# A change to a kernel

A Trainium2 kernel in Tile for eight cores. Each change is traced through the code before it is run; then its result is given, and at the end why.

## The inputs

From the reference program:

~~~python
kernel_name = 'mk_perceiver_d1_seqx_r4_b5b664'
~~~

The reference program's inputs, by name, type and shape, before any split over the cores:

~~~text
x: bfloat16 [64, 64, 256]
ctx_768: bfloat16 [64, 256, 192]
L0_xattn_Wq: bfloat16 [256, 512]
L0_xattn_Wk: bfloat16 [192, 512]
L0_xattn_Wv: bfloat16 [192, 512]
L0_xattn_Wo: bfloat16 [512, 256]
L0_xattn_bo: bfloat16 [256]
L0_attn_Wq: bfloat16 [256, 256]
L0_attn_bq: bfloat16 [256]
L0_attn_Wk: bfloat16 [256, 256]
L0_attn_bk: bfloat16 [256]
L0_attn_Wv: bfloat16 [256, 256]
L0_attn_bv: bfloat16 [256]
L0_attn_Wo: bfloat16 [256, 256]
L0_attn_bo: bfloat16 [256]
L0_attn_rw: bfloat16 [16, 16, 64]
L0_ffn_router_w: bfloat16 [256, 8]
L0_ffn_w_in: bfloat16 [8, 256, 256]
L0_ffn_b_in: bfloat16 [8, 256]
L0_ffn_w_out: bfloat16 [8, 256, 256]
L0_ffn_b_out: bfloat16 [8, 256]
~~~

## The kernel

This version passes the check below. Lines that stand in the diff are not repeated here, as marked.

~~~python
import concourse.bass as bass
import concourse.tile as tile
from concourse import libnrt, mybir
F32 = mybir.dt.float32
BF16 = mybir.dt.bfloat16
ALU = mybir.AluOpType
ACTF = mybir.ActivationFunctionType
# ... lines 8 to 14 stand in the diff
    return {"x": (_CORES, None, None), "ctx_768": (_CORES, None, None)}
def kernel(tc, ins, outs):
    nc = tc.nc
    out = outs[0]
    V, S, G, P, D = nc.vector, nc.scalar, nc.gpsimd, nc.tensor, nc.sync
    with (
        tc.sbuf_pool(name="const", bufs=1) as cst,
        tc.sbuf_pool(name="work", bufs=2) as wk,
# ... lines 23 to 64 stand in the diff
        D.dma_start(out=bin_b[:], in_=ins["L0_ffn_b_in"][:, :].rearrange("e (m p) -> p e m", p=128), allow_slow_non_contiguous=True)
        bout = cst.tile([8, 256], BF16, name="bout")
# ... lines 67 to 298 stand in the diff
                                 qp[:, pr % 4, pr // 4, tt * 128 + bb * 64 : tt * 128 + bb * 64 + 64], kvbd[t][:, bb, pr, :],
                                 start=True, stop=True)
                nv = n_ps[:, 0:272].rearrange("p (h e) -> p h e", h=16)
                rn = wk.tile([128, 16], F32, tag="rn", name="rn")
                V.tensor_scalar(out=rn[:], in0=nv[:, :, 16], scalar1=1e-6, scalar2=None, op0=ALU.add)
# ... lines 304 to 370 stand in the diff
            for arm in tc.SwitchCoreId([ET.Pool, ET.SP], n=128):
                rank = arm.logical % 8
                root = libnrt.PhysicalAddress.from_phys(
                    libnrt.logical_to_physical_core_id(arm.logical - rank, 0))
                if rank:
                    mask = libnrt.get_dma_mask_from_physical(arm.pa.phys, root.phys)
                    for t in range(NT):
                        cc.remote_dma(gath[:, t, rank - 1, :], osb[t][:], remote_sem=cc.sems[t],
                                      pid=root.pnc, routing_id=root.rid, dma_engine_mask=mask)
                else:
                    cc.wait_entry_barrier(synchronizes=[gath[:]])
                    for t in range(NT):
                        n = 0
                        for r in range(1, 8):
                            src = libnrt.logical_to_physical_core_id(arm.logical + r, 0)
                            n += libnrt.get_dma_mask_from_physical(src, root.phys).bit_count()
                        cc.wait_inc(cc.sems[t], n, acquire=[gath[:, t]])
                        D.dma_start(out=outv[t][:, 0, :], in_=osb[t][:])
                        D.dma_start(out=outv[t][:, 1:8, :], in_=gath[:, t])
~~~

## The check

Each version is built for the chip and then run in the instruction-level simulator with its race detector on. The run must end, and the outputs must be finite and agree with the reference within bounds. A version can fail by a data race, a semaphore race, a deadlock, NaN or inf, wrong values, a read of memory that it has not written, or a refusal by the build. The simulator fills memory that was never written with NaN and refuses most reads of bytes that still belong to an earlier tile. Tile gives a tile its slot at its first write; tiles of one tag take their slots in the order in which the code first writes them, while other ready work may be reordered; a deadlock over slots is found when the kernel is built. The race detector takes semaphore waits and drains, with what follows from them, as order. Queue order serves between TensorE's matmuls and transposes, except in the row-tile case below; on another engine it does not order a compute instruction's write after an earlier compute instruction's read, whatever the distance. It also counts as data races, when nothing orders them, two engines on one PSUM bank and 32-partition quadrant, reads included; two matmuls from different row tiles of one tiling mode into one bank and quadrant; and two Pool instructions in which different Q7 cores both read or both write the same 16 partitions, the cores being counted from each operand's start partition. A wait on an engine's compute instruction covers its earlier compute instructions. Most reads of SBUF or PSUM bytes last written under another tensor's name are refused, padding included.

## Change 1, to the kernel above

~~~diff
--- before.py
+++ after.py
@@ -8,7 +8,6 @@
 AX = mybir.AxisListType
 ET = mybir.EngineType
 _CORES = ("core_a", "core_b", "hbm")
-NB = 8
 NT = 4
 BIG = -3.0e38
 def input_shard_spec():
@@ -23,42 +22,45 @@
         tc.sbuf_pool(name="keep", bufs=1) as kp_,
         tc.psum_pool(name="ps", bufs=2) as ps,
     ):
+        ctx = cst.tile([128, 8, 2, 192], BF16, name="ctx")
+        ctxv = ins["ctx_768"][:, :, :].rearrange("b (p u) c -> p b u c", u=2)
         x_sb = cst.tile([128, NT, 256], BF16, name="x_sb")
-        D.dma_start(out=x_sb[:], in_=ins["x"][:, :, :].rearrange("(t b) i d -> (b i) t d", t=NT))
+        xv = ins["x"][:, :, :].rearrange("(t b) i d -> (b i) t d", t=NT)
         wk_sb = cst.tile([128, 2, 512], BF16, name="wk_sb")
-        D.dma_start(out=wk_sb[:, 0, :], in_=ins["L0_xattn_Wk"][0:128, :])
-        D.dma_start(out=wk_sb[:, 1, :], in_=ins["L0_xattn_Wk"][64:192, :])
+        wv_sb = cst.tile([128, 2, 512], BF16, name="wv_sb")
         wq_sb = cst.tile([128, 2, 512], BF16, name="wq_sb")
+        D.dma_start(out=ctx[:, 0:2], in_=ctxv[:, 0:2])
+        S.dma_start(out=x_sb[:, 0:2], in_=xv[:, 0:2])
+        for ab in range(2):
+            D.dma_start(out=wk_sb[:, ab, :], in_=ins["L0_xattn_Wk"][64 * ab : 64 * ab + 128, :])
         S.dma_start(out=wq_sb[:], in_=ins["L0_xattn_Wq"][:, :].rearrange("(k p) e -> p k e", p=128))
-        ctx = cst.tile([128, 16, 194], BF16, name="ctx")
-        ctxv = ins["ctx_768"][:, :, :].rearrange("b (u p) c -> p (b u) c", p=128)
-        for i in range(4):
-            eng = S if i % 2 else D
-            eng.dma_start(out=ctx[:, 4 * i : 4 * i + 4, 0:192], in_=ctxv[:, 4 * i : 4 * i + 4, :])
-        wvl = cst.tile([128, 8, 65], BF16, name="wvl")
-        wvh = cst.tile([65, 8, 65], BF16, name="wvh")
-        G.memset(wvl[:, :, 64:65], 0.0)
-        G.memset(wvh[:], 0.0)
-        G.memset(wvh[64:65, :, 64:65], 1.0)
-        G.memset(ctx[:, :, 192:194], 1.0)
-        wv = ins["L0_xattn_Wv"]
-        D.dma_start(out=wvl[:, :, 0:64], in_=wv[0:128, :].rearrange("c (h d) -> c h d", h=8))
-        D.dma_start(out=wvh[0:64, :, 0:64], in_=wv[128:192, :].rearrange("c (h d) -> c h d", h=8))
+        for ab in range(2):
+            S.dma_start(out=wv_sb[:, ab, :], in_=ins["L0_xattn_Wv"][64 * ab : 64 * ab + 128, :])
+        D.dma_start(out=ctx[:, 2:4], in_=ctxv[:, 2:4])
+        D.dma_start(out=x_sb[:, 2:4], in_=xv[:, 2:4])
+        D.dma_start(out=ctx[:, 4:8], in_=ctxv[:, 4:8])
         wo_sb = cst.tile([128, 4, 256], BF16, name="wo_sb")
         D.dma_start(out=wo_sb[:], in_=ins["L0_xattn_Wo"][:, :].rearrange("(k p) e -> p k e", p=128))
         bc = {}
-        for nm in ("L0_xattn_bo", "L0_attn_bo", "L0_attn_bv"):
+        def bcast(nm):
             bc[nm] = cst.tile([128, 256], BF16, name="bc_" + nm)
             D.dma_start(out=bc[nm][:], in_=ins[nm][:].unsqueeze(0).to_broadcast([128, 256]))
         lw = {}
-        for nm in ("Wq", "Wk", "Wv", "Wo"):
+        def load_lw(nm):
             lw[nm] = cst.tile([128, 2, 256], BF16, name="l" + nm)
             D.dma_start(out=lw[nm][:], in_=ins["L0_attn_" + nm][:, :].rearrange("(k p) e -> p k e", p=128))
+        bcast("L0_xattn_bo")
+        rw_sb = cst.tile([128, 2, 64], BF16, name="rw_sb")
+        D.dma_start(out=rw_sb[:], in_=ins["L0_attn_rw"][:, :, :].rearrange("(m h) d f -> (h d) m f", m=2))
         lb = cst.tile([128, 2, 2], BF16, name="lb")
         for i, nm in enumerate(("bq", "bk")):
             D.dma_start(out=lb[:, i, :], in_=ins["L0_attn_" + nm][:].rearrange("(m p) -> p m", p=128), allow_slow_non_contiguous=True)
-        rw_sb = cst.tile([128, 2, 64], BF16, name="rw_sb")
-        D.dma_start(out=rw_sb[:], in_=ins["L0_attn_rw"][:, :, :].rearrange("(m h) d f -> (h d) m f", m=2))
+        load_lw("Wq")
+        load_lw("Wk")
+        load_lw("Wv")
+        bcast("L0_attn_bv")
+        load_lw("Wo")
+        bcast("L0_attn_bo")
         rt_sb = cst.tile([128, 2, 8], BF16, name="rt_sb")
         D.dma_start(out=rt_sb[:], in_=ins["L0_ffn_router_w"][:, :].rearrange("(k p) e -> p k e", p=128))
         bin_b = cst.tile([128, 8, 2], BF16, name="bin_b")
@@ -67,232 +69,224 @@
         D.dma_start(out=bout[:], in_=ins["L0_ffn_b_out"][:, :])
         win = cst.tile([128, 8, 2, 256], BF16, name="win")
         wout = cst.tile([128, 8, 2, 256], BF16, name="wout")
-        for i in range(4):
-            D.dma_start(out=win[:, 2 * i : 2 * i + 2], in_=ins["L0_ffn_w_in"][2 * i : 2 * i + 2, :, :].rearrange("e (k p) h -> p e k h", p=128))
-        for i in range(4):
-            D.dma_start(out=wout[:, 2 * i : 2 * i + 2], in_=ins["L0_ffn_w_out"][2 * i : 2 * i + 2, :, :].rearrange("e (k p) h -> p e k h", p=128))
+        for i in range(2):
+            D.dma_start(out=win[:, 4 * i : 4 * i + 4], in_=ins["L0_ffn_w_in"][4 * i : 4 * i + 4, :, :].rearrange("e (k p) h -> p e k h", p=128))
+            D.dma_start(out=wout[:, 4 * i : 4 * i + 4], in_=ins["L0_ffn_w_out"][4 * i : 4 * i + 4, :, :].rearrange("e (k p) h -> p e k h", p=128))
         ident = cst.tile([128, 128], BF16, name="ident")
-        G.memset(ident[:], 0.0)
+        V.memset(ident[:], 0.0)
         G.affine_select(out=ident[:], in_=ident[:], compare_op=ALU.not_equal, fill=1.0, base=0,
                         pattern=[[-1, 128]], channel_multiplier=1)
         mhalf = cst.tile([128, NT], F32, name="mhalf")
-        G.memset(mhalf[:], -0.5)
-        sel = cst.tile([8, 8, 128], BF16, name="sel")
-        G.memset(sel[:], 0.0)
-        G.affine_select(out=sel[:], in_=sel[:], compare_op=ALU.not_equal, fill=1.0, base=0,
-                        pattern=[[-1, 8], [0, 128]], channel_multiplier=1)
-        par = cst.tile([128, 2], F32, name="par")
-        idv = ident[:].rearrange("p (a two d) -> p two a d", two=2, d=16)
-        for hh in range(2):
-            V.tensor_reduce(out=par[:, hh : hh + 1], in_=idv[:, hh], axis=AX.XY, op=ALU.add)
-        rwbd = cst.tile([128, 2, 128], BF16, name="rwbd")
-        for hh in range(2):
-            V.tensor_scalar(out=rwbd[:, :, hh * 64 : hh * 64 + 64], in0=rw_sb[:], scalar1=par[:, hh : hh + 1],
-                            scalar2=None, op0=ALU.mult)
-        lbf = cst.tile([128, 2, 2], F32, name="lbf")
-        G.tensor_copy(lbf[:], lb[:])
-        binf = cst.tile([128, 8, 2], F32, name="binf")
-        G.tensor_copy(binf[:], bin_b[:])
+        V.memset(mhalf[:], -0.5)
+        v_sb = cst.tile([128, 16, 8, 65], BF16, name="v_sb")
+        V.memset(v_sb[:, :, :, 64:65], 1.0)
         vext, kvbd = [], []
         for t in range(NT):
             v_ = cst.tile([128, 16, 17], BF16, name=f"vext{t}")
-            G.memset(v_[:, :, 16:17], 1.0)
+            V.memset(v_[:, :, 16:17], 1.0)
             vext.append(v_)
             k_ = cst.tile([128, 2, 8, 34], BF16, name=f"kvbd{t}")
-            G.memset(k_[:], 0.0)
+            V.memset(k_[:], 0.0)
             kvbd.append(k_)
         m8 = []
         for t in range(NT):
             a = cst.tile([128, 8], F32, name=f"m8_{t}")
-            G.memset(a[:, 2:8], BIG)
+            V.memset(a[:, 2:8], BIG)
             b = cst.tile([128, 14], F32, name=f"lgx{t}")
-            G.memset(b[:, 8:14], BIG)
+            V.memset(b[:, 8:14], BIG)
             m8.append((a, b))
-        xb = kp_.tile([128, NT, 256], F32, name="xb")
-        for t in range(NT):
-            G.tensor_tensor(out=xb[:, t, :], in0=x_sb[:, t, :], in1=bc["L0_xattn_bo"][:], op=ALU.add)
-        def layernorm(dst, src, t):
-            st = wk.tile([128, 6], F32, tag="st", name="st", bufs=4)
-            mv = wk.tile([128, 2], F32, tag="mv", name="mv", bufs=4)
-            rs = wk.tile([128, 1], F32, tag="rs", name="rs", bufs=4)
-            V.bn_stats(out=st[:], in_=src)
-            V.bn_aggr(out=mv[:], in_=st[:])
-            V.tensor_scalar(out=rs[:], in0=mv[:, 1:2], scalar1=1e-5, scalar2=None, op0=ALU.add)
-            G.tensor_tensor(out=rs[:], in0=rs[:], in1=mhalf[:, 0:1], op=ALU.pow)
-            V.tensor_scalar(out=dst, in0=src, scalar1=mv[:, 0:1], scalar2=rs[:], op0=ALU.subtract, op1=ALU.mult)
-        def one(name="m", dt=F32, cols=512, parts=128):
-            return ps.tile([128, cols], dt, tag="one", name=name, bufs=4)
-        def big(name="b"):
-            return ps.tile([128, 2, 512], F32, tag="big", name=name, bufs=2)
-        def transposes(dst, pieces, evac):
-            tp = one("tp", BF16, 1024)
-            for i, a in enumerate(pieces):
-                P.transpose(tp[:, i * 128 : i * 128 + 128], a, ident[:])
-            evac(dst, tp[:, 0 : 128 * len(pieces)])
-        ctxT = cst.tile([128, 2, 2048], BF16, name="ctxT")
-        wkT = cst.tile([128, 4, 2, 128], BF16, name="wkT")
-        wkh = cst.tile([128, 4, 128], BF16, name="wkh")
-        G.memset(wkh[:], 0.0)
-        for ab in range(2):
-            tp = one("tpw", BF16, 1024)
-            for pr in range(4):
-                P.transpose(tp[:, pr * 128 : pr * 128 + 128], wk_sb[:, ab, pr * 128 : pr * 128 + 128], ident[:])
-            tv = tp[:, 0:512].rearrange("p (r c) -> p r c", r=4)
-            S.copy(wkT[:, :, ab, :], tv)
-        G.tensor_copy(wkh[0:64, :, 64:128], wkT[0:64, :, 1, 64:128])
-        G.tensor_copy(wkh[64:128, :, 0:64], wkT[64:128, :, 0, 0:64])
-        xnT = kp_.tile([128, 2, 512], BF16, name="xnT")
-        for t in range(NT):
-            xn = wk.tile([128, 256], BF16, tag="xn", name="xn")
-            layernorm(xn[:], x_sb[:, t, :], t)
-            tp = one("tpx", BF16, 1024)
+        sel = cst.tile([8, 8, 128], BF16, name="sel")
+        V.memset(sel[:], 0.0)
+        def late_constants():
+            G.affine_select(out=sel[:], in_=sel[:], compare_op=ALU.not_equal, fill=1.0, base=0,
+                            pattern=[[-1, 8], [0, 128]], channel_multiplier=1)
+            idv = ident[:].rearrange("p (a two d) -> p two a d", two=2, d=16)
+            par = cst.tile([128, 2], F32, name="par")
+            for hh in range(2):
+                V.tensor_reduce(out=par[:, hh : hh + 1], in_=idv[:, hh], axis=AX.XY, op=ALU.add)
+                V.tensor_scalar(out=rwbd[:, :, hh * 64 : hh * 64 + 64], in0=rw_sb[:], scalar1=par[:, hh : hh + 1],
+                                scalar2=None, op0=ALU.mult)
+            G.tensor_copy(lbf[:], lb[:])
+            G.tensor_copy(binf[:], bin_b[:])
+        rwbd = cst.tile([128, 2, 128], BF16, name="rwbd")
+        lbf = cst.tile([128, 2, 2], F32, name="lbf")
+        binf = cst.tile([128, 8, 2], F32, name="binf")
+        def bank(name, dt=F32, tag="m"):
+            return ps.tile([128, 512 if dt is F32 else 1024], dt, tag=tag, name=name, bufs=7 if tag == "m" else 1)
+        def layernorm(src, n):
+            mv = wk.tile([128, n, 2], F32, tag=f"mv{n}", name="mv", bufs=4)
+            rs = wk.tile([128, n], F32, tag=f"rs{n}", name="rs", bufs=4)
+            for i, s in enumerate(src):
+                st = wk.tile([128, 6], F32, tag="st", name="st", bufs=4)
+                V.bn_stats(out=st[:], in_=s)
+                V.bn_aggr(out=mv[:, i, :], in_=st[:])
+            V.tensor_scalar(out=rs[:], in0=mv[:, :, 1], scalar1=1e-5, scalar2=None, op0=ALU.add)
+            G.tensor_tensor(out=rs[:], in0=rs[:], in1=mhalf[:, 0:n], op=ALU.pow)
+            res = []
+            for i, s in enumerate(src):
+                xn = wk.tile([128, 256], BF16, tag="xn", name="xn", bufs=4)
+                V.tensor_scalar(out=xn[:], in0=s, scalar1=mv[:, i, 0:1], scalar2=rs[:, i : i + 1], op0=ALU.subtract, op1=ALU.mult)
+                res.append(xn)
+            return res
+        def turn(dst, xn, copy):
+            tp = bank("tpx", BF16)
             for k in range(2):
                 P.transpose(tp[:, k * 128 : k * 128 + 128], xn[:, k * 128 : k * 128 + 128], ident[:])
-            V.tensor_copy(xnT[:, :, t * 128 : t * 128 + 128], tp[:, 0:256].rearrange("p (k c) -> p k c", k=2))
-        for i in range(4):
+            copy(dst, tp[:, 0:256].rearrange("p (k c) -> p k c", k=2))
+        ctxT = cst.tile([128, NT, 2, 512], BF16, name="ctxT")
+        kT = cst.tile([128, NT, 4, 512], BF16, name="kT")
+        def context(t):
+            tp = bank("tpc", BF16)
             for ab in range(2):
-                tp = one("tpc", BF16, 1024)
                 for u in range(4):
-                    P.transpose(tp[:, u * 128 : u * 128 + 128], ctx[:, 4 * i + u, ab * 64 : ab * 64 + 128], ident[:])
-                V.tensor_copy(ctxT[:, ab, i * 512 : i * 512 + 512], tp[:, 0:512])
+                    P.transpose(tp[:, ab * 512 + u * 128 : ab * 512 + u * 128 + 128],
+                                ctx[:, 2 * t + u // 2, u % 2, ab * 64 : ab * 64 + 128], ident[:])
+            V.tensor_copy(ctxT[:, t].rearrange("p a j -> p (a j)"), tp[:])
+            A, B = ctxT[:, t, 0, :], ctxT[:, t, 1, :]
+            for g in range(2):
+                pe_, po_ = bank("k_ps"), bank("k_ps")
+                ce, co = slice(256 * g, 256 * g + 128), slice(256 * g + 128, 256 * g + 256)
+                P.matmul(pe_[:], wk_sb[:, 0, ce], A, start=True, stop=False)
+                P.matmul(po_[:], wk_sb[:, 1, co], B, start=True, stop=False)
+                P.matmul(pe_[:], wk_sb[64:128, 1, ce], B[64:128], start=False, stop=True)
+                P.matmul(po_[:], wk_sb[0:64, 0, co], A[0:64], start=False, stop=True)
+                S.copy(kT[:, t, 2 * g, :], pe_[:])
+                S.copy(kT[:, t, 2 * g + 1, :], po_[:])
+            for g in range(2):
+                pe_, po_ = bank("v_ps"), bank("v_ps")
+                je, jo = slice(256 * g, 256 * g + 128), slice(256 * g + 128, 256 * g + 256)
+                P.matmul(pe_[:], A[:, je], wv_sb[:, 0, :], start=True, stop=False)
+                P.matmul(po_[:], B[:, jo], wv_sb[:, 1, :], start=True, stop=False)
+                P.matmul(pe_[:], B[64:128, je], wv_sb[64:128, 1, :], start=False, stop=True)
+                P.matmul(po_[:], A[0:64, jo], wv_sb[0:64, 0, :], start=False, stop=True)
+                V.tensor_copy(v_sb[:, 4 * t + 2 * g, :, 0:64], pe_[:].rearrange("p (h d) -> p h d", h=8))
+                V.tensor_copy(v_sb[:, 4 * t + 2 * g + 1, :, 0:64], po_[:].rearrange("p (h d) -> p h d", h=8))
+        xnT = kp_.tile([128, 2, 512], BF16, name="xnT")
         qT = kp_.tile([128, 4, 512], BF16, name="qT")
-        qA = kp_.tile([128, 2, 4, 512], BF16, name="qA")
-        qH = kp_.tile([128, 4, 512], BF16, name="qH")
-        for pr in range(4):
-            q_ps = one("q")
-            for k in range(2):
-                P.matmul(q_ps[:], wq_sb[:, k, pr * 128 : pr * 128 + 128], xnT[:, k, :], start=(k == 0), stop=(k == 1))
-            S.copy(qT[:, pr, :], q_ps[:])
-            for hh in range(2):
-                r = slice(hh * 64, hh * 64 + 64)
-                l_ps = one("ql")
-                P.matmul(l_ps[:], wkT[r, pr, hh, :], qT[r, pr, :], start=True, stop=True)
-                (V.tensor_copy if hh else S.copy)(qA[:, hh, pr, :], l_ps[:])
-            h_ps = one("qh")
-            P.matmul(h_ps[:], wkh[:, pr, :], qT[:, pr, :], start=True, stop=True)
-            V.tensor_copy(qH[:, pr, :], h_ps[:])
+        xb = kp_.tile([128, NT, 256], F32, name="xb")
+        def queries(hf):
+            hs = slice(256 * hf, 256 * hf + 256)
+            xns = layernorm([x_sb[:, 2 * hf + i, :] for i in range(2)], 2)
+            for i in range(2):
+                c = hf * 256 + i * 128
+                turn(xnT[:, :, c : c + 128], xns[i], V.tensor_copy)
+            for g in range(2):
+                q_ps = bank("q")
+                for pr in range(2):
+                    for k in range(2):
+                        e0 = (2 * g + pr) * 128
+                        P.matmul(q_ps[:, pr * 256 : pr * 256 + 256], wq_sb[:, k, e0 : e0 + 128], xnT[:, k, hs], start=(k == 0), stop=(k == 1))
+                S.copy(qT[:, 2 * g : 2 * g + 2, hs], q_ps[:].rearrange("p (r c) -> p r c", r=2))
+        def residual(hf):
+            for i in range(2):
+                t = 2 * hf + i
+                G.tensor_tensor(out=xb[:, t, :], in0=x_sb[:, t, :], in1=bc["L0_xattn_bo"][:], op=ALU.add)
         x1 = kp_.tile([128, NT, 256], F32, name="x1")
         x1b = kp_.tile([128, NT, 256], F32, name="x1b")
         xn2T = kp_.tile([128, 2, 512], BF16, name="xn2T")
         den_all = kp_.tile([128, NT, 8], F32, name="den_all")
-        for t in range(NT):
-            ulo = wk.tile([128, 2, 2, 4, 64], BF16, tag="ulo", name="ulo")
-            ulo = wk.tile([128, 8, 128], BF16, tag="ulo", name="ulo")
-            uhi = wk.tile([65, 8, 128], BF16, tag="uhi", name="uhi")
+        def xattn(t):
+            p = []
             for bb in range(2):
-                b = 2 * t + bb
-                s_ps = big("s")
-                tok = slice(b * 64, b * 64 + 64)
+                tok = slice(t * 128 + bb * 64, t * 128 + bb * 64 + 64)
+                sp = [bank("s_ps"), bank("s_ps")]
+                p_sb = wk.tile([128, 2, 2, 4, 64], BF16, tag="p", name="p_sb", bufs=4)
+                for u in range(2):
+                    j0 = bb * 256 + u * 128
+                    for pr in range(4):
+                        for hh in range(2):
+                            r = slice(hh * 64, hh * 64 + 64)
+                            c0 = (u * 4 + pr) * 64
+                            P.matmul(sp[hh][:, c0 : c0 + 64], kT[r, t, pr, j0 : j0 + 128], qT[r, pr, tok],
+                                     start=True, stop=True, skip_group_check=True)
                 for hh in range(2):
-                    for jt in range(2):
-                        j0 = b * 256 + jt * 128
-                        P.matmul(s_ps[:, hh, jt * 256 : jt * 256 + 256], ctxT[:, hh, j0 : j0 + 128], qA[:, hh, :, tok],
-                                 start=(jt == 0), stop=False, skip_group_check=True)
-                for jt in range(2):
-                    j0 = b * 256 + jt * 128
-                    for hh in range(2):
-                        r = slice(64, 128) if hh == 0 else slice(0, 64)
-                        P.matmul(s_ps[:, hh, jt * 256 : jt * 256 + 256], ctxT[r, 1 - hh, j0 : j0 + 128], qH[r, :, tok],
-                                 start=False, stop=(jt == 1), skip_group_check=True)
-                p_sb = wk.tile([128, 2, 4, 2, 64], BF16, tag="p", name="p_sb", bufs=3)
-                S.activation(p_sb[:].rearrange("p j r h i -> p h j r i"),
-                             s_ps[:].rearrange("p h (j r i) -> p h j r i", j=2, r=4), ACTF.Exp, scale=0.125)
-                lo_ps = one("ulo_ps")
-                hi_ps = one("uhi_ps")
-                for jt in range(2):
-                    rhs = p_sb[:, jt].rearrange("p r h i -> p (r h i)")
-                    P.matmul(lo_ps[:], ctx[:, 2 * b + jt, 0:128], rhs, start=(jt == 0), stop=(jt == 1))
-                for jt in range(2):
-                    rhs = p_sb[:, jt].rearrange("p r h i -> p (r h i)")
-                    P.matmul(hi_ps[0:65, :], ctx[:, 2 * b + jt, 128:193], rhs, start=(jt == 0), stop=(jt == 1))
-                dsl = slice(bb * 64, bb * 64 + 64)
-                V.tensor_copy(ulo[:, :, dsl], lo_ps[:].rearrange("p (h i) -> p h i", h=8))
-                V.tensor_copy(uhi[:, :, dsl], hi_ps[0:65, :].rearrange("p (h i) -> p h i", h=8))
+                    S.activation(p_sb[:, hh].rearrange("p u r i -> p (u r i)"), sp[hh][:], ACTF.Exp, scale=0.125)
+                p.append(p_sb)
             o_sb = wk.tile([128, 8, 64], BF16, tag="o", name="o_sb")
             rden = wk.tile([128, 8], F32, tag="rden", name="rden")
             for g in range(2):
-                o_ps = one("o_ps")
+                o_ps = bank("o_ps")
                 ov = o_ps[:, 0:260].rearrange("p (h e) -> p h e", h=4)
                 for h4 in range(4):
                     h = 4 * g + h4
-                    P.matmul(ov[:, h4, :], ulo[:, h, :], wvl[:, h, :], start=True, stop=False)
-                    P.matmul(ov[:, h4, :], uhi[:, h, :], wvh[:, h, :], start=False, stop=True)
-                V.reciprocal(rden[:, 4 * g : 4 * g + 4], ov[:, :, 64])
+                    for u in range(2):
+                        for bb in range(2):
+                            P.matmul(ov[bb * 64 : bb * 64 + 64, h4, :], p[bb][:, h % 2, u, h // 2, :],
+                                     v_sb[:, 4 * t + 2 * bb + u, h, :], start=(u == 0), stop=(u == 1), skip_group_check=True)
+                V.tensor_copy(den_all[:, t, 4 * g : 4 * g + 4], ov[:, :, 64])
+                V.reciprocal(rden[:, 4 * g : 4 * g + 4], den_all[:, t, 4 * g : 4 * g + 4])
                 V.tensor_tensor(out=o_sb[:, 4 * g : 4 * g + 4, :], in0=ov[:, :, 0:64],
                                 in1=rden[:, 4 * g : 4 * g + 4].unsqueeze(2).to_broadcast([128, 4, 64]), op=ALU.mult)
-            tp = one("tpo", BF16, 1024)
+            tp = bank("tpo", BF16)
             oT = wk.tile([128, 4, 128], BF16, tag="oT", name="oT")
             for k in range(4):
                 P.transpose(tp[:, k * 128 : k * 128 + 128], o_sb[:, 2 * k : 2 * k + 2, :].rearrange("p h d -> p (h d)"), ident[:])
-            S.copy(oT[:].rearrange("p k c -> p (k c)"), tp[:, 0:512])
-            y_ps = one("y_ps")
+            V.tensor_copy(oT[:].rearrange("p k c -> p (k c)"), tp[:, 0:512])
+            y_ps = bank("y_ps")
             for k in range(4):
                 P.matmul(y_ps[:, 0:256], oT[:, k, :], wo_sb[:, k, :], start=(k == 0), stop=(k == 3))
             V.tensor_tensor(out=x1[:, t, :], in0=xb[:, t, :], in1=y_ps[:, 0:256], op=ALU.add)
             G.tensor_tensor(out=x1b[:, t, :], in0=x1[:, t, :], in1=bc["L0_attn_bo"][:], op=ALU.add)
-            xn = wk.tile([128, 256], BF16, tag="xn", name="xn2")
-            layernorm(xn[:], x1[:, t, :], t)
-            tp = one("tpx2", BF16, 1024)
-            for k in range(2):
-                P.transpose(tp[:, k * 128 : k * 128 + 128], xn[:, k * 128 : k * 128 + 128], ident[:])
-            V.tensor_copy(xn2T[:, :, t * 128 : t * 128 + 128], tp[:, 0:256].rearrange("p (k c) -> p k c", k=2))
+            (xn,) = layernorm([x1[:, t, :]], 1)
+            turn(xn2T[:, :, t * 128 : t * 128 + 128], xn, S.copy)
         x2 = kp_.tile([128, NT, 256], F32, name="x2")
         xn3T = kp_.tile([128, 2, 512], BF16, name="xn3T")
         gT = kp_.tile([8, 512], BF16, name="gT")
-        for hf in range(2):
+        def linear(hf):
             hs = slice(hf * 256, hf * 256 + 256)
             qk = []
-            for i, nm in enumerate(("Wq", "Wk")):
-                a_ps = one("a_ps")
+            for i, nm in enumerate(("Wk", "Wq")):
+                a_ps = bank("a_ps")
                 a_sb = wk.tile([128, 2, 256], BF16, tag="a" + nm, name="a_sb")
                 for m in range(2):
                     for k in range(2):
                         P.matmul(a_ps[:, m * 256 : m * 256 + 256], lw[nm][:, k, m * 128 : m * 128 + 128], xn2T[:, k, hs],
                                  start=(k == 0), stop=(k == 1))
-                    S.activation(a_sb[:, m, :], a_ps[:, m * 256 : m * 256 + 256], ACTF.Identity, bias=lbf[:, i, m : m + 1])
+                    S.activation(a_sb[:, m, :], a_ps[:, m * 256 : m * 256 + 256], ACTF.Identity, bias=lbf[:, 1 - i, m : m + 1])
                 qk.append(a_sb)
-            q2, k2 = qk
+            k2, q2 = qk
+            kp = wk.tile([128, 4, 2, 2, 128], BF16, tag="kp", name="kp")
+            qp = wk.tile([128, 4, 2, 256], BF16, tag="qp", name="qp")
+            kb = [bank("kb") for _ in range(4)]
+            for tt in range(2):
+                for m in range(2):
+                    for r in range(4):
+                        rs = slice(32 * r, 32 * r + 32)
+                        c0 = (tt * 2 + m) * 128
+                        P.matmul(kb[r][:, c0 : c0 + 128], k2[rs, m, tt * 128 : tt * 128 + 128], rwbd[rs, m, :],
+                                 start=True, stop=True, tile_position=(32 * r, 0))
+            for r in range(4):
+                V.tensor_scalar(out=kp[:, r].rearrange("p t m f -> p (t m f)"), in0=kb[r][:], scalar1=0.0, scalar2=1e-6,
+                                op0=ALU.max, op1=ALU.add)
             for tt in range(2):
                 t = 2 * hf + tt
-                v_ps = one("v_ps")
+                v_ps = bank("v_ps")
                 for k in range(2):
                     P.matmul(v_ps[:, 0:256], xn2T[:, k, t * 128 : t * 128 + 128], lw["Wv"][:, k, :], start=(k == 0), stop=(k == 1))
                 V.tensor_tensor(out=vext[t][:, :, 0:16], in0=v_ps[:, 0:256].rearrange("p (h d) -> p h d", h=16),
                                 in1=bc["L0_attn_bv"][:].rearrange("p (h d) -> p h d", h=16), op=ALU.add)
-            qp = wk.tile([128, 4, 2, 256], BF16, tag="qp", name="qp")
-            kp = wk.tile([128, 4, 2, 2, 128], BF16, tag="kp", name="kp")
-            kb = [big("kb0"), big("kb1")]
-            for tt in range(2):
-                for m in range(2):
-                    for r in range(4):
-                        rs = slice(32 * r, 32 * r + 32)
-                        c0 = (tt * 2 + m) * 128
-                        P.matmul(kb[r // 2][:, r % 2, c0 : c0 + 128], k2[rs, m, tt * 128 : tt * 128 + 128], rwbd[rs, m, :],
-                                 start=True, stop=True, tile_position=(32 * r, 0))
-            for i in range(2):
-                V.tensor_scalar(out=kp[:, 2 * i : 2 * i + 2].rearrange("p r t m f -> p r (t m f)"), in0=kb[i][:], scalar1=0.0, scalar2=1e-6,
-                                op0=ALU.max, op1=ALU.add)
-            qb = [big("qb0"), big("qb1")]
+            qb = [bank("qb") for _ in range(4)]
             for m in range(2):
                 for r in range(4):
                     rs = slice(32 * r, 32 * r + 32)
-                    P.matmul(qb[r // 2][:, r % 2, m * 256 : m * 256 + 256], rwbd[rs, m, :], q2[rs, m, :],
+                    P.matmul(qb[r][:, m * 256 : m * 256 + 256], rwbd[rs, m, :], q2[rs, m, :],
                              start=True, stop=True, tile_position=(32 * r, 0))
-            for i in range(2):
-                V.tensor_scalar(out=qp[:, 2 * i : 2 * i + 2].rearrange("p r m f -> p r (m f)"), in0=qb[i][:], scalar1=0.0, scalar2=1e-6,
+            for r in range(4):
+                V.tensor_scalar(out=qp[:, r].rearrange("p m f -> p (m f)"), in0=qb[r][:], scalar1=0.0, scalar2=1e-6,
                                 op0=ALU.max, op1=ALU.add)
             for tt in range(2):
                 t = 2 * hf + tt
-                kv_ps = big("kv_ps")
+                kv_ps = [bank("kv_ps"), bank("kv_ps")]
                 for pr in range(8):
                     for bb in range(2):
                         r = slice(bb * 64, bb * 64 + 64)
-                        P.matmul(kv_ps[:, bb, pr * 34 : pr * 34 + 34], kp[r, pr % 4, tt, pr // 4, :],
+                        P.matmul(kv_ps[bb][:, pr * 34 : pr * 34 + 34], kp[r, pr % 4, tt, pr // 4, :],
                                  vext[t][r, 2 * pr : 2 * pr + 2, :].rearrange("p h d -> p (h d)"), start=True, stop=True)
-                kvv = kv_ps[:, :, 0:272].rearrange("p b (r e) -> p b r e", r=8)
-                S.copy(kvbd[t][0:64, :, :, 0:17], kvv[0:64, :, :, 0:17])
-                V.tensor_copy(kvbd[t][64:128, :, :, 17:34], kvv[64:128, :, :, 17:34])
-                n_ps = one("n_ps")
+                for bb in range(2):
+                    kvv = kv_ps[bb][:, 0:272].rearrange("p (r e) -> p r e", r=8)
+                    S.copy(kvbd[t][0:64, bb, :, 0:17], kvv[0:64, :, 0:17])
+                    S.copy(kvbd[t][64:128, bb, :, 17:34], kvv[64:128, :, 17:34])
+                n_ps = bank("n_ps")
                 for pr in range(8):
                     for bb in range(2):
                         P.matmul(n_ps[bb * 64 : bb * 64 + 64, pr * 34 : pr * 34 + 34],
@@ -304,67 +298,96 @@
                 V.reciprocal(rn[:], rn[:])
                 o2 = wk.tile([128, 16, 16], BF16, tag="o2", name="o2")
                 V.tensor_tensor(out=o2[:], in0=nv[:, :, 0:16], in1=rn[:].unsqueeze(2).to_broadcast([128, 16, 16]), op=ALU.mult)
-                tp = one("tpo2", BF16, 1024)
                 o2T = wk.tile([128, 2, 128], BF16, tag="o2T", name="o2T")
-                for k in range(2):
-                    P.transpose(tp[:, k * 128 : k * 128 + 128], o2[:, 8 * k : 8 * k + 8, :].rearrange("p h d -> p (h d)"), ident[:])
-                S.copy(o2T[:].rearrange("p k c -> p (k c)"), tp[:, 0:256])
-                y_ps = one("y2_ps")
+                turn(o2T[:], o2[:].rearrange("p h d -> p (h d)"), S.copy)
+                y_ps = bank("y2_ps")
                 for k in range(2):
                     P.matmul(y_ps[:, 0:256], o2T[:, k, :], lw["Wo"][:, k, :], start=(k == 0), stop=(k == 1))
                 V.tensor_tensor(out=x2[:, t, :], in0=x1b[:, t, :], in1=y_ps[:, 0:256], op=ALU.add)
-                xn = wk.tile([128, 256], BF16, tag="xn", name="xn3")
-                layernorm(xn[:], x2[:, t, :], t)
-                tp = one("tpx3", BF16, 1024)
+                (xn,) = layernorm([x2[:, t, :]], 1)
+                turn(xn3T[:, :, t * 128 : t * 128 + 128], xn, S.copy)
+        def router(hf):
+            lg_ps = bank("lg_ps")
+            mx = wk.tile([128, 2, 8], F32, tag="mx", name="mx")
+            rep = wk.tile([128, 2, 14], F32, tag="rep", name="rep")
+            z = wk.tile([128, 2, 8], F32, tag="z", name="z")
+            th = wk.tile([128, 2, 8], F32, tag="th", name="th")
+            pe = wk.tile([128, 2, 8], F32, tag="pe", name="pe")
+            sm = wk.tile([128, 2], F32, tag="sm", name="sm")
+            gb = wk.tile([128, 2, 8], BF16, tag="gb", name="gb")
+            for tt in range(2):
+                t = 2 * hf + tt
+                tsl = slice(t * 128, t * 128 + 128)
                 for k in range(2):
-                    P.transpose(tp[:, k * 128 : k * 128 + 128], xn[:, k * 128 : k * 128 + 128], ident[:])
-                tsl = slice(t * 128, t * 128 + 128)
-                V.tensor_copy(xn3T[:, :, tsl], tp[:, 0:256].rearrange("p (k c) -> p k c", k=2))
-                lg_ps = one("lg_ps")
-                for k in range(2):
-                    P.matmul(lg_ps[:, 0:8], xn3T[:, k, tsl], rt_sb[:, k, :], start=(k == 0), stop=(k == 1))
+                    P.matmul(lg_ps[:, tt * 8 : tt * 8 + 8], xn3T[:, k, tsl], rt_sb[:, k, :], start=(k == 0), stop=(k == 1))
                 top, lgx = m8[t]
-                V.tensor_copy(lgx[:, 0:8], lg_ps[:, 0:8])
-                mx = wk.tile([128, 8], F32, tag="mx", name="mx")
-                V.max(out=mx[:], in_=lgx[:, 0:8])
-                V.tensor_copy(top[:, 0:2], mx[:, 0:2])
-                rep = wk.tile([128, 14], F32, tag="rep", name="rep")
-                V.match_replace(out=rep[:], in_to_replace=top[:], in_values=lgx[:], imm_value=BIG)
-                nm = wk.tile([128, 1], F32, tag="nm", name="nm")
-                V.tensor_scalar(out=nm[:], in0=mx[:, 0:1], scalar1=-1.0, scalar2=None, op0=ALU.mult)
-                pe = wk.tile([128, 8], F32, tag="pe", name="pe")
-                sm = wk.tile([128, 1], F32, tag="sm", name="sm")
-                S.activation(pe[:], lgx[:, 0:8], ACTF.Exp, bias=nm[:], accum_out=sm[:])
-                V.reciprocal(sm[:], sm[:])
-                gt = wk.tile([128, 8], F32, tag="gt", name="gt")
-                V.scalar_tensor_tensor(out=gt[:], in0=rep[:, 0:8], scalar=BIG, in1=pe[:], op0=ALU.is_equal, op1=ALU.mult)
-                gb = wk.tile([128, 8], BF16, tag="gb", name="gb")
-                V.tensor_scalar(out=gb[:], in0=gt[:], scalar1=sm[:], scalar2=None, op0=ALU.mult)
-                tg = one("tg", BF16, 1024)
-                P.transpose(tg[0:8, 0:128], gb[:], ident[:])
-                V.tensor_copy(gT[:, tsl], tg[0:8, 0:128])
-        hg = kp_.tile([128, 8, 2, 512], BF16, name="hg")
-        for e in range(8):
-            h_ps = big("h_ps")
-            h_sb = wk.tile([128, 2, 512], BF16, tag="h", name="h_sb", bufs=3)
-            for m in range(2):
-                for k in range(2):
-                    P.matmul(h_ps[:, m, :], win[:, e, k, m * 128 : m * 128 + 128], xn3T[:, k, :], start=(k == 0), stop=(k == 1))
-                S.activation(h_sb[:, m, :], h_ps[:, m, :], ACTF.Gelu_apprx_tanh, bias=binf[:, e, m : m + 1])
-            g_ps = one("g_ps")
-            P.matmul(g_ps[:], sel[:, e, :], gT[:], start=True, stop=True)
-            V.tensor_tensor(out=hg[:, e], in0=h_sb[:], in1=g_ps[:].unsqueeze(1).to_broadcast([128, 2, 512]), op=ALU.mult)
-        osb = []
-        for t in range(NT):
-            tsl = slice(t * 128, t * 128 + 128)
-            y_ps = one("ye_ps")
-            P.matmul(y_ps[:, 0:256], gT[:, tsl], bout[:], start=True, stop=False)
+                V.tensor_copy(lgx[:, 0:8], lg_ps[:, tt * 8 : tt * 8 + 8])
+                V.max(out=mx[:, tt, :], in_=lgx[:, 0:8])
+                V.tensor_scalar(out=z[:, tt, :], in0=lgx[:, 0:8], scalar1=mx[:, tt, 0:1], scalar2=None, op0=ALU.subtract)
+                V.tensor_copy(top[:, 0:2], mx[:, tt, 0:2])
+                V.match_replace(out=rep[:, tt, :], in_to_replace=top[:], in_values=lgx[:], imm_value=BIG)
+            S.activation(th[:], z[:], ACTF.Tanh, scale=0.5)
+            V.tensor_scalar(out=z[:], in0=th[:], scalar1=-1.0, scalar2=1.0, op0=ALU.mult, op1=ALU.add)
+            V.reciprocal(z[:], z[:])
+            V.scalar_tensor_tensor(out=pe[:], in0=th[:], scalar=1.0, in1=z[:], op0=ALU.add, op1=ALU.mult)
+            V.tensor_reduce(out=sm[:], in_=pe[:], axis=AX.X, op=ALU.add)
+            V.reciprocal(sm[:], sm[:])
+            V.scalar_tensor_tensor(out=pe[:], in0=rep[:, :, 0:8], scalar=BIG, in1=pe[:], op0=ALU.is_equal, op1=ALU.mult)
+            V.tensor_tensor(out=gb[:], in0=pe[:], in1=sm[:].unsqueeze(2).to_broadcast([128, 2, 8]), op=ALU.mult)
+            tg = bank("tg", BF16)
+            for tt in range(2):
+                P.transpose(tg[0:8, tt * 128 : tt * 128 + 128], gb[:, tt, :], ident[:])
+            V.tensor_copy(gT[:, hf * 256 : hf * 256 + 256], tg[0:8, 0:256])
+        osb = [kp_.tile([128, 256], BF16, name=f"osb{t}") for t in range(NT)]
+        def experts(hf):
+            hs = slice(hf * 256, hf * 256 + 256)
+            y_ps = bank("ye_ps", tag="y")
+            for tt in range(2):
+                P.matmul(y_ps[:, tt * 256 : tt * 256 + 256], gT[:, hf * 256 + tt * 128 : hf * 256 + tt * 128 + 128], bout[:],
+                         start=(tt == 0), stop=False, skip_group_check=True)
+            hgs = {}
+            def project(e):
+                for tt in range(2):
+                    for k in range(2):
+                        P.matmul(y_ps[:, tt * 256 : tt * 256 + 256], hgs[e][:, k, tt * 128 : tt * 128 + 128], wout[:, e, k, :],
+                                 start=False, stop=(e == 7 and k == 1), skip_group_check=True)
             for e in range(8):
-                for k in range(2):
-                    P.matmul(y_ps[:, 0:256], hg[:, e, k, tsl], wout[:, e, k, :], start=False, stop=(e == 7 and k == 1))
-            o = kp_.tile([128, 256], BF16, name=f"osb{t}")
-            V.tensor_tensor(out=o[:], in0=x2[:, t, :], in1=y_ps[:, 0:256], op=ALU.add)
-            osb.append(o)
+                h_ps = bank("h_ps")
+                h_sb = wk.tile([128, 2, 256], BF16, tag="h", name="h_sb", bufs=3)
+                for m in range(2):
+                    for k in range(2):
+                        P.matmul(h_ps[:, m * 256 : m * 256 + 256], win[:, e, k, m * 128 : m * 128 + 128], xn3T[:, k, hs], start=(k == 0), stop=(k == 1))
+                    S.activation(h_sb[:, m, :], h_ps[:, m * 256 : m * 256 + 256], ACTF.Gelu_apprx_tanh, bias=binf[:, e, m : m + 1])
+                g_ps = bank("g_ps")
+                P.matmul(g_ps[:, 0:256], sel[:, e, :], gT[:, hs], start=True, stop=True)
+                hg = wk.tile([128, 2, 256], BF16, tag="hg", name="hg", bufs=3)
+                V.tensor_tensor(out=hg[:], in0=h_sb[:], in1=g_ps[:, 0:256].unsqueeze(1).to_broadcast([128, 2, 256]), op=ALU.mult)
+                hgs[e] = hg
+                if e:
+                    project(e - 1)
+            project(7)
+            for tt in range(2):
+                t = 2 * hf + tt
+                V.tensor_tensor(out=osb[t][:], in0=x2[:, t, :], in1=y_ps[:, tt * 256 : tt * 256 + 256], op=ALU.add)
+        queries(0)
+        context(0)
+        xattn(0)
+        residual(0)
+        context(1)
+        xattn(1)
+        late_constants()
+        linear(0)
+        router(0)
+        context(2)
+        queries(1)
+        residual(1)
+        xattn(2)
+        context(3)
+        xattn(3)
+        linear(1)
+        router(1)
+        experts(0)
+        experts(1)
         gath = kp_.tile([128, NT, 7, 256], BF16, name="gath")
         outv = out[:, :, :].rearrange("b i d -> (b i) d").rearrange("(r t p) d -> t p r d", r=8, t=NT)
         with tc.collective(replica_groups=[list(range(8))], shared_outs=[gath[:]], sems=NT) as cc:
~~~

### Trace

1. The diff, hunk by hunk.
 - Header: `NB` goes.
 - Loads: `ctx` becomes [128, 8, 2, 192] with rows split as `(p u)`. `wv_sb` replaces `wvl`/`wvh`. `x_sb` and `ctx` arrive in pieces. The small loads are reordered through `bcast` and `load_lw`.
 - Constants: memsets move from Pool to Vector. `par`, `rwbd`, `lbf`, `binf` move into `late_constants()`. `v_sb` gets a ones column.
 - PSUM: tags "one" and "big" become "m" (7 bufs) and "y" (1 buf).
 - Helpers: `layernorm`, `turn`, `context`, `queries`, `residual`, `xattn`. `qA`, `qH`, `wkT`, `wkh` go, and `kT`, `v_sb` come.
 - `linear`, `router` and `experts` become functions per half. `kb`, `qb`, `kv_ps` become lists of banks. The gate softmax uses Tanh. `y_ps` packs two groups.
 - End: a new call sequence beginning `queries(0)`, `context(0)`, `xattn(0)`, `residual(0)`.

2. Header and loads. `NB` appears in no printed line after the change. `wk_sb[:, ab, :]` takes rows 64·ab to 64·ab+128: ab=0 gives rows 0–127, ab=1 gives 64–191. `wv_sb` is the same. `ctx` pieces 0:2, 2:4, 4:8 cover all eight b. `x_sb` pieces 0:2 and 2:4 cover NT=4. Every byte later read from these tiles has a DMA in front of it in code order.

3. Does the new `ctx` row split break attention? Row j = 2p+u is put on partition p, plane u. For t=0, `ctx[:, 2 * t + u // 2, u % 2, ...]` with u=0..3 gives (b0,0), (b0,1), (b1,0), (b1,1), so columns 0–127, 128–255, 256–383, 384–511 of `ctxT`. Keys and values are built from the same `ctxT`; softmax sums over all j, so a permutation shared by both is harmless. In `v_sb[:, 4 * t + 2 * g, ...]`, g is the batch and the even plane is u=0, matching `v_sb[:, 4 * t + 2 * bb + u, h, :]`.

4. Key accumulation. `pe_` takes A (channels 0–127) with `wk_sb[:, 0]`, then `B[64:128]` (channels 128–191) with `wk_sb[64:128, 1]`: 192 channels, each once. `po_` takes B (64–191), then `A[0:64]` (0–63): also complete. Each bank has one full-height matmul and one 64-row matmul, so two row tiles of one tiling mode never meet in a bank. Start flags are set on the first only. The values follow the same split.

5. Scores. `sp[hh]` is written only from rows hh·64, so the two row tiles have separate banks. Columns `(u * 4 + pr) * 64` for u=0,pr=0 are 0, for u=1,pr=3 are 448–511: one full bank. Every matmul is a single start/stop group, so clearing bits harms nothing already complete. The Exp reads 512 columns, all written.

6. Output groups in `o_ps`: for h4=0 the order is (u0,bb0), (u0,bb1), (u1,bb0), (u1,bb1). The bb halves cover partitions 0–63 and 64–127, different quadrants. The Trainium skill's PSUM page says a start clears the bank only on the quadrants written, so bb1's start leaves bb0's bits set, and u1 accumulates. The next h4 starts after the previous has closed. This holds, at 260 fp32 columns.

7. The end of `xattn`: `V.tensor_tensor(out=x1[:, t, :], in0=xb[:, t, :], in1=y_ps[:, 0:256], op=ALU.add)`. Who writes `xb[:, 0, :]` before this? The declaration `xb = kp_.tile([128, NT, 256], F32, name="xb")` writes nothing. `queries(0)` writes `xnT` and `qT`. `context(0)` writes `ctxT`, `kT`, `v_sb`. The only writer of `xb` is in `residual`: `G.tensor_tensor(out=xb[:, t, :], in0=x_sb[:, t, :], in1=bc["L0_xattn_bo"][:], op=ALU.add)`. Before the change that loop stood ahead of all attention.

8. Run the call list. `queries(0)`, `context(0)`, then `xattn(0)` reads `xb[:, 0, :]`. Then `residual(0)` writes planes 0 and 1. `xattn(1)` reads plane 1, written. `residual(1)` writes planes 2 and 3, before `xattn(2)` and `xattn(3)`. Only t=0 is read ahead of its write. Could the scheduler move the Pool write forward? Dependencies are drawn from code order; the read comes first, so the later write is a write after read and is kept behind it. So the read of 128 × 256 fp32 of `xb` finds no bytes ever written under that name; it is the tile's first access, even ahead of its first write and so of its slot.

9. PSUM tags: 7 "m" banks and 1 "y" bank make 8. In `linear`, four `kb` banks are written and drained by Vector, then `v_ps`, then four `qb`; each drain depends only on its own matmuls. `kb[r]` holds only row tile r. `kv_ps[bb]` holds only rows bb·64. No bank waits on a later one.

10. `linear` operands. With order ("Wk", "Wq"), the bias is `lbf[:, 1 - i, ...]`: i=0 takes index 1, which is bk; i=1 takes bq. Then `k2, q2 = qk`. `late_constants()` runs before `linear(0)`, so `rwbd`, `lbf`, `binf`, `sel` are written before their readers.

11. Router: th = tanh(z/2), and (1+th)/(1−th) equals exp(z); at z=0 it gives 1. z ≤ 0 keeps the denominator between 1 and 2. `rep[:, :, 0:8]` is fully written by the two `match_replace` calls.

12. Experts: `y_ps` starts only at tt=0; that clears the whole bank's bits, so tt=1's first matmul overwrites its own columns and later ones add. `hg` has 3 bufs; at trip e only e−1 and e are live. `osb` is written for both halves before the collective.

13. Weighing. The arithmetic and banks checked above hold. The fault is `xattn(0)` placed in front of `residual(0)`: `xb[:, 0, :]` is read before any write on every schedule. NaN in x1 would be the consequence if the read were let through, but the unwritten read itself comes first. The forecast is a failure as a read of memory never written.

Verdict before the run: it reads memory that it has not written, or goes out of bounds (chance of passing: 3 in 100).

### Result

The version read memory that it had not written, or went out of bounds.

~~~text
concourse.bass_interp.WorkerFailure: Worker process crashed during simulation: 2 (exit code 1), 3 (exit code 1), 4 (exit code 1), 5 (exit code 1), 6 (exit code 1), 7 (exit code 1), 8 (exit code 1)
Worker 2 raised RuntimeError: Attempt to read data for sbuf tensor xb_204 (id: 53) accessed memory that's uninitialized
(The other workers' errors are in this exception's `raised`, and on stderr.)
~~~

## Trying a fix

Steps 7 and 8 of the trace already found this fault. Worker 2 names `xb_204`: that is `xb`, whose plane 0 `xattn(0)` reads while `residual(0)`, its only writer, is called one line later. Moving that call ahead of `xattn(0)` supplies the missing write.

~~~diff
--- before.py
+++ after.py
@@ -372,6 +372,6 @@
         queries(0)
         context(0)
+        residual(0)
         xattn(0)
-        residual(0)
         context(1)
         xattn(1)
~~~

With `residual(0)` in front, planes 0 and 1 of `xb` are written before `xattn(0)` and `xattn(1)` read them, and `residual(1)` already precedes `xattn(2)`. Its inputs, `x_sb[:, 0:2]` and the bias, are loaded earlier in code order. The swap adds no tile and no bank. The risk left is a second fault that the early stop hid, such as a race between row tiles or a value error in the rewritten stages. Chance of passing: 85 in 100.

The patched version passed the check.

The pass confirms that plane 0 of `xb` needed its producer earlier in the code, and that no second fault hid behind the early stop in the simulator; the patched version was not run on a chip. The patch cures the fault and keeps every stage of the change. It gives up only the place of `residual(0)` behind `xattn(0)`. Another place would be between `queries(0)` and `context(0)`.

## Why change 1 failed

Under Tile, dependencies follow the order in which the code creates the instructions: a write created after a read is held behind it and cannot supply it. Before the change, the loop that filled all planes of `xb` stood ahead of all attention, and that protected the add.

The code settles the chip: with no producer, the add takes whatever SBUF holds, and x1 for that token tile is wrong. A chip run is harmed (not run).

The trace in hindsight. The forecast was right, and by the real cause; steps 7 and 8 decided it. The failure agrees with step 8, which ruled out that the scheduler moves the Pool write ahead of the read. The patched version differs from the failing one only in that call's place, so its pass also bears out, in the simulator, the closures of steps 3 to 6 and 9 to 12; for the chip they remain not run.

To carry over. When a change turns straight-line code into functions called per half, list for each tile the call that writes each slice and the call that first reads it, and check that the write's call comes first; under Tile a producer written later in the code becomes a write after the read.
